# Rotary linear attention, output projection, layer norms and gated feed-forward

A Trainium2 kernel in Tile, and a series of changes to it. Each change is traced through the code, then its result is given.

The first phase walks 128 slots of token block, head group and pair. It leaves attention numerators, denominators and reciprocals in DRAM tiles. The second completes the output projection, whose tile 0 is multiplied at the end of the first, applies a layer norm to 32 token tiles, and starts the feed-forward transform. The feed-forward runs 32 up-projection iterations of seven block products each and writes `hop_d`, and the down loop walks `order` over eight units and seven products. Operands are split by `hilo` into high and low float32r parts for TensorE. Tile derives the waits, slots are shared by tag, and `d1` takes over the bytes of the closed `g1`. An instruction given to `tc.keep_in_program_order` stays behind the instruction written last before it on the same engine, while other ready work may move.

## The inputs

The reference program's inputs, by name, type and shape:

~~~text
L0_attn_x: float32 [1, 4096, 512]
L0_attn_Wq: float32 [2048, 512]
L0_attn_Wk: float32 [512, 512]
L0_attn_Wv: float32 [512, 512]
L0_attn_Wo: float32 [512, 2048]
L0_ffn_SU_ug: float32 [512]
L0_ffn_SU_dp: float32 [2048]
L0_ffn_Wscale_ug: float32 [4096]
L0_ffn_Wscale_dp: float32 [512]
L0_ffn_W_up: float32 [2048, 512]
L0_ffn_W_gate: float32 [2048, 512]
L0_ffn_W_down: float32 [512, 2048]
~~~

## The kernel

This version passes the check below. Parts that the changes do not touch are left out, as marked.

~~~python
from contextlib import ExitStack
import numpy as np
import concourse.bass as bass
import concourse.tile as tile
from concourse import mybir
from concourse._compat import with_exitstack
F32 = mybir.dt.float32
F32R = mybir.dt.float32r
I32 = mybir.dt.int32
AF = mybir.ActivationFunctionType
ALU = mybir.AluOpType
AX = mybir.AxisListType
PSUM = bass.MemoryType.PSUM
DRAM = bass.MemoryType.DRAM
NTOK, DM, NH, KVH, HD, INTER = 4096, 512, 16, 4, 128, 2048
TB = 256
NB = NTOK // TB
EPS_DEN = 1e-6
EPS_LN = 1e-5
QA = 5
SA = 1
TAIL = 4
LAG = 1
def rsqrt_small(nc, pool, v, tag):
    n = v.shape[1]
    y = pool.tile([128, n], F32, tag=tag + "y", name=tag + "y")
    a = pool.tile([128, n], F32, tag=tag + "a", name=tag + "a")
    nc.scalar.activation(a, v, AF.Sqrt)
    nc.vector.reciprocal(y, a)
    nc.vector.tensor_tensor(a, y, y, ALU.mult)
    nc.vector.tensor_tensor(a, a, v, ALU.mult)
    nc.vector.tensor_scalar(a, a, -0.5, 1.5, ALU.mult, ALU.add)
    nc.vector.tensor_tensor(y, y, a, ALU.mult)
    return y
# ... lines 35 to 40 left out
):
    nc = tc.nc
    V, S, G, T = nc.vector, nc.scalar, nc.gpsimd, nc.tensor
    def dma(dst, src, pin=False):
        if dst.dtype == F32R:
            dst = dst.bitcast(F32)
        if src.dtype == F32R:
            src = src.bitcast(F32)
        i = nc.sync.dma_start(dst, src)
        if pin:
            tc.keep_in_program_order(i)
    cpool = ctx.enter_context(tc.tile_pool(name="cpool", bufs=1))
    wres = ctx.enter_context(tc.tile_pool(name="wres", bufs=28))
    praw = ctx.enter_context(tc.tile_pool(name="praw", bufs=3))
    pout = ctx.enter_context(tc.tile_pool(name="pout", bufs=3))
    dram = ctx.enter_context(tc.tile_pool(name="dram", bufs=1, space=DRAM))
    num_d = [dram.tile([128, KVH, 512], F32, name=f"num_d{t}") for t in range(32)]
    den_d = [dram.tile([KVH, 4, 2, 64], F32, name=f"den_d{t}") for t in range(32)]
    rec_d = [dram.tile([2048], F32, name=f"rec_d{t}") for t in range(32)]
    y_d = [dram.tile([128, DM], F32, name=f"y_d{t}") for t in range(32)]
    xs_d = [dram.tile([128, 2, 1024], F32, name=f"xs_d{b}") for b in range(NB)]
    yq_d = [[dram.tile([128, 2, 512], F32, name=f"yq_d{f}_{k}") for k in range(7)] for f in range(4)]
    was_d = [{k: dram.tile([128, 512], F32, name=f"was_d{p}{k}") for k in ("S1", "S2", "S3", "S4")} for p in range(8)]
    hop_d = [dram.tile([7, 2, 128, 8, 256], F32, name=f"hop_d{f}") for f in range(4)]
    wdop_d = [dram.tile([128, 8, 256], F32, name=f"wdop_d{k}") for k in range(7)]
    idt = cpool.tile([128, 128], F32, name="idt")
    rowm_s = cpool.tile([128, 1], F32, name="rowm_s")
    selr = cpool.tile([128, 4, 4], F32R, name="selr")
    sel32 = cpool.tile([128, 16], F32, name="sel32")
    first = []
    def pin(i):
        tc.keep_in_program_order(i)
    def load_raw(src):
        pool, tag = first.pop(0) if first else (praw, "raw")
        raw = pool.tile([128, 512], F32, tag=tag, name="raw")
        dma(raw, src)
        return raw
    def hilo(hi, lo, src, eng=V, pinned=False):
        i = S.activation(hi, src, AF.Copy)
        j = eng.tensor_tensor(lo, src, hi.bitcast(F32), ALU.subtract)
        if pinned:
            pin(i)
            pin(j)
    def load_w(src, pool=wres, eng=V, raw=None, **kw):
        raw = load_raw(src) if raw is None else raw
        hi, lo = (pool.tile([128, 512], F32R, tag="w", name=n, **kw) for n in ("wh", "wl"))
        hilo(hi, lo, raw, eng)
        return hi, lo
    WO = {}
    RAW0 = {}
    WR = {}
    def wo_raw(h, raw):
        WR[h] = raw
        dma(raw, wo[h], True)
    def wo_split(eng, *hs):
        for h in hs:
            if h < NH - 4:
                hi, lo = (wres.tile([128, 512], F32R, tag="w", name=x) for x in ("wh", "wl"))
            else:
                w = late["p"].tile([128, 2, 512], F32R, tag="wx", name="wx", bufs=4)
                hi, lo = w[:, 0], w[:, 1]
            hilo(hi, lo, WR.pop(h), eng, True)
            WO[h] = (hi, lo)
    late = {}
    def recip_load(b):
        dn = pout.tile([128, 2, 16], F32, tag="dn", name="dn", bufs=2)
        for j in range(2):
            dma(dn[:, j], den_d[2 * b + j].rearrange("g h c q -> (g h c q)").rearrange("(p n) -> p n", p=128), True)
        return b, dn
    def recip(b, dn):
        pin(V.reciprocal(dn, dn))
        for j in range(2):
            dma(rec_d[2 * b + j].rearrange("(p n) -> p n", p=128), dn[:, j])
    cur = {}
    RB = {}
    def pre_rb(k):
        if k < 128:
            pool, m = (late["p"], 3) if k < 6 or (k - 8) % 5 < 3 else (late["c2"], 2)
            RB[k] = pool.tile([128, 512], F32, tag="rb", name="rb", bufs=m)
            dma(RB[k], rec_d[k // 4][k % 4 * 512:k % 4 * 512 + 512].partition_broadcast(128), k < 10)
    def pre_yp(t):
        if t % 2 == 0:
            cur["yp"] = (late["c2"].tile([128, 2, DM], F32, tag="yp", name="yp", bufs=2) if t // 2 % 3 else
                         late["p"].tile([128, 2, DM], F32, tag="yp", name="yp", bufs=1))
        cur.setdefault(t, {})["yp"] = cur["yp"]
        dma(cur["yp"][:, t % 2], x_n[t * 128:(t + 1) * 128])
    def pre(t):
        if 5 <= t <= 13 and t % 2:
            if t > 5:
                recip(*cur["dn"])
            if t < 13:
                cur["dn"] = recip_load(NB - 4 + (t - 5) // 2)
        cur[t] = dict(nt=late["p"].tile([128, 16, 128], F32, tag="nt", name="nt", bufs=2))
        dma(cur[t]["nt"], num_d[t].rearrange("p g n -> p (g n)"), t < 3)
        pre_yp(t)
    def wo_tile(t, ps, after=None, gs=range(KVH)):
        i = 12 * gs[0]
        for g in gs:
            oh, ol = cur[t][g]
            for h in range(4):
                wh, wl = WO[4 * g + h]
                for l, r in ((oh, wh), (oh, wl), (ol, wh)):
                    T.matmul(ps, l[:, h], r, start=i == 0, stop=i == 47)
                    i += 1
            if after is not None:
                after(g)
    with ExitStack() as es:
        early = ExitStack()
        pe = early.enter_context(tc.tile_pool(name="ae", bufs=2, side="right"))
        p1 = es.enter_context(tc.tile_pool(name="a1", bufs=1))
        p2 = es.enter_context(tc.tile_pool(name="a2", bufs=2))
        p3 = es.enter_context(tc.tile_pool(name="a3", bufs=3))
        pmm = es.enter_context(tc.tile_pool(name="pmm", bufs=3, space=PSUM))
        psc = es.enter_context(tc.tile_pool(name="psc", bufs=1, space=PSUM))
        pnum = es.enter_context(tc.tile_pool(name="pnum", bufs=2, space=PSUM))
        pden = es.enter_context(tc.tile_pool(name="pden", bufs=1, space=PSUM))
        pst = es.enter_context(tc.tile_pool(name="pst", bufs=1, space=PSUM))
        ones4 = p1.tile([128, 4], F32, name="ones4")
        G.memset(ones4, 1.0)
        neg1 = p1.tile([128, 1], F32, name="neg1")
        G.memset(neg1, -1.0)
        warm = wres.tile([128, 256], F32R, tag="w", name="warm")
        V.tensor_copy(warm, ones4[:, 0:1].to_broadcast([128, 256]))
        ps_warm = pmm.tile([128, 256], F32, tag="mm", name="ps_warm")
        for i in range(15):
            T.matmul(ps_warm, warm[:, 0:128], warm, start=i == 0, stop=i == 14)
        W = {}
        blk = {}
        def weights_v(s, j):
            W["v", s, j] = load_w(wv[s, :, j * 512:(j + 1) * 512], raw=RAW0.pop(("v", s, j), None))
        def weights_k(s, g):
            W["k", s, g] = load_w(wk[2 * s + g], raw=RAW0.pop(("k", s, g), None))
        def weights_q(s, g):
            for h in range(4):
                W["q", s, g, h] = load_w(wq[8 * s + 4 * g + h], raw=RAW0.pop(("q", s, g, h), None),
                                         eng=G if h % 2 else V)
        def load_x(n):
            b = n % NB
            hi = pe.tile([128, 4, 256], F32R, tag="xh", name="xh")
            lo = pe.tile([128, 4, 256], F32R, tag="xl", name="xl")
# ... lines 181 to 194 left out
            if csb is None:
                csb = pe.tile([128, 2, 256], F32, tag="csb", name="csb")
                dma(csb, cs[b])
            blk[n] = dict(xh=hi, xl=lo, csb=csb)
        def proj_v(n):
            s, b = divmod(n, NB)
            B = blk[n]
            ps = pmm.tile([128, 2, 256], F32, tag="mm", name="ps_v")
# ... lines 203 to 210 left out
            v32 = pe.tile([128, 2, 256], F32, tag="v32", name="v32")
            S.activation(v32, ps, AF.Copy)
            vhl = p1.tile([128, 2, 2, 256], F32R, tag="vhl", name="vhl")
# ... lines 214 to 216 left out
            vd = p2.tile([128, 2, 4, 256], F32R, tag="vd", name="vd")
# ... lines 218 to 221 left out
            vs = p1.tile([128, 2, 256], F32, tag="vs", name="vs")
# ... lines 223 to 229 left out
        def rope(ps, csb, f, stay=False):
            cosb = csb[:, 0:1].to_broadcast([128, 2, 256])
            sinb = csb[:, 1:2].to_broadcast([128, 2, 256])
            sw = pe.tile([128, 2, 256], F32, tag="sw", name="sw", bufs=3)
# ... lines 234 to 238 left out
            x1 = ps if stay else pe.tile([128, 2, 256], F32, tag="x1", name="x1", bufs=3)
# ... lines 240 to 245 left out
        def proj(n, keys):
            B = blk[n]
            ps = pmm.tile([128, 2, 256], F32, tag="mm", name="ps_qk")
            for j, key in enumerate(keys):
                i = 0
                for k in range(4):
                    for wa, xa in ((0, "xh"), (0, "xl"), (1, "xh")):
                        T.matmul(ps[:, j], W[key][wa][:, k * 128:(k + 1) * 128], B[xa][:, k],
                                 start=i == 0, stop=i == 11)
                        i += 1
            return ps
        def proj_k(n):
            s, b = divmod(n, NB)
            B = blk[n]
            ps = proj(n, [("k", s, 0), ("k", s, 1)])
            kft = pe.tile([128, 2, 320], F32, tag="kft", name="kft")
# ... lines 262 to 266 left out
            khl = p2.tile([128, 2, 4, 2, 64], F32R, tag="khl", name="khl")
# ... lines 268 to 272 left out
            z = p2.tile([128, 2, 4], F32, tag="z", name="z")
            dz = p2.tile([128, 2, 4], F32, tag="dz", name="dz")
# ... lines 275 to 281 left out
        def nat_k(n):
            B = blk[n]
            kft = B["kft"]
            pt = pst.tile([128, 2, 2, 128], F32, tag="st", name="pt")
            for g in range(2):
                for j in range(2):
                    T.transpose(pt[:, g, j], kft[:, g, 1 + 128 * j:129 + 128 * j], idt)
            kfn = p1.tile([128, 2, 2, 128], F32, tag="kfn", name="kfn")
            S.activation(kfn, pt, AF.Copy)
            B["kfn"] = kfn
            B["S"] = []
        def state(n, g):
            s, b = divmod(n, NB)
            B = blk[n]
            ps = pst.tile([128, 4, 128], F32, tag="st", name="ps_s")
# ... lines 297 to 300 left out
            s32 = p3.tile([128, 4, 128], F32, tag="s32", name="s32")
# ... lines 302 to 310 left out
            sh = p3.tile([128, 4, 128], F32R, tag="sh", name="sh")
            sl = p3.tile([128, 4, 128], F32R, tag="sl", name="sl")
# ... lines 313 to 317 left out
        def proj_q(j):
            n, g, hp = j // 4, j // 2 % 2, j % 2
            s, b = divmod(n, NB)
            B = blk[n]
            ps = proj(n, [("q", s, g, 2 * hp), ("q", s, g, 2 * hp + 1)])
            f = yield from rope(ps, B["csb"], None, hp == 1)
            if hp == 0:
                B["q", g] = tuple(p3.tile([128, 4, 256], F32R, tag=t, name=t, bufs=4) for t in ("qh", "ql"))
            qh, ql = (a[:, 2 * hp:2 * hp + 2] for a in B["q", g])
            S.activation(qh, f, AF.Copy)
            yield
            V.tensor_tensor(ql, f, qh.bitcast(F32), ALU.subtract)
        def scores(j):
            n, g, p = slots[j]
            B = blk[n]
            qh, ql = B["q", g]
            pool, tag = (pmm, "mm") if j >= NQ - TAIL and j % 2 else (psc, "sc")
            ps = pool.tile([128, 2, 256], F32, tag=tag, name="ps_sc")
# ... lines 336 to 342 left out
            am = p2.tile([64, 512], F32, tag="am", name="am")
            A = p3.tile([128, 2, 256], F32R, tag="A", name="A", bufs=4)
# ... lines 345 to 355 left out
        def av(n, g, p):
            s, b = divmod(n, NB)
            B = blk[n]
            A = B.pop(("A", g, p))
# ... lines 360 to 362 left out
            if p == 0:
                B["den", g] = pden.tile([4, 256], F32, tag="den", name="ps_den")
            den = B["den", g]
            ps = pnum.tile([128, 2, 256], F32, tag="num", name="ps_num")
# ... lines 367 to 375 left out
            num = p3.tile([128, 4, 2, 64], F32, tag="num", name="num")
# ... lines 377 to 379 left out
            if p == 1:
                ds = pout.tile([4, 256], F32, tag="ds", name="ds", bufs=2)
# ... lines 382 to 385 left out
        def wcomb(p):
            r = {}
            for it in range(2):
                for kh in range(2):
                    x = wres.tile([128, 2, 2, 128], F32, tag="w", name="wsum")
# ... lines 391 to 394 left out
            for key, o, a, b, op in (("S3", (0, 0), (0, 0), (1, 0), ALU.subtract), ("S1", (1, 0), (1, 0), (1, 1), ALU.add),
                                     ("S2", (1, 1), (0, 0), (1, 1), ALU.subtract), ("S4", (0, 1), (0, 1), (1, 1), ALU.add)):
                pin(G.tensor_tensor(r[o], r[a], r[b], op))
                yield
                yield
                dma(was_d[p][key], r[o].rearrange("p u k m -> p (u k m)"), True)
        def wcomb_all():
            for p in range(8):
                yield from wcomb(p)
                yield
                yield
        O0 = {}
        def o_load(g, hi, lo):
            if g < 2:
                nt = praw.tile([128, 512], F32, tag="raw", name="nt0")
                dma(nt, num_d[0][:, g], True)
                rb = praw.tile([128, 512], F32, tag="raw", name="rb0")
                dma(rb, rec_d[0][g * 512:(g + 1) * 512].partition_broadcast(128), True)
            else:
                nt = ntx[:, g]
                dma(nt, num_d[0][:, g], True)
                pre_rb(g)
                rb = RB.pop(g)
            O0[g] = (hi, lo, nt, rb)
        def o_mul(g, eng=G):
            pin(eng.tensor_tensor(O0[g][3], O0[g][2], O0[g][3], ALU.mult))
        def o_split(g, eng):
            hi, lo, nt, rb = O0[g]
            if hi is None:
                hi, lo = (wres.tile([128, 4, 128], F32R, tag="w", name=x) for x in ("oh0", "ol0"))
            hilo(hi, lo, rb.rearrange("p (h n) -> p h n", h=4), eng, True)
            cur.setdefault(g // 4, {})[g % 4] = (hi, lo)
        N = 2 * NB
        slots = [(n, g, p) for n in range(N) for g in range(2) for p in range(2)]
        NQ = len(slots)
        first.extend([(praw, "raw")] * 3 + [(p3, t) for t in ("num", "s32", "sh", "sl") for _ in range(3)])
        def early_raw(key, src):
            RAW0[key] = load_raw(src)
        for j in range(2):
            early_raw(("x", 0, j), x_t[0, :, j * 512:(j + 1) * 512])
# ... lines 435 to 438 left out
        RAW0["cs"] = pe.tile([128, 2, 256], F32, tag="csb", name="csb")
# ... lines 440 to 454 left out
        def go(gen):
            if gen is not None:
                next(gen, None)
        def run(gen):
            for _ in gen:
                pass
# ... lines 461 to 482 left out
        for i, (n, g, p) in enumerate(slots):
# ... lines 484 to 551 left out
            elif i == 113:
                o_load(1, *(wres.tile([128, 4, 128], F32R, tag="w", name=x) for x in ("oh0", "ol0")))
# ... lines 554 to 557 left out
            elif i == 118:
                for h in range(3):
                    wo_raw(h, praw.tile([128, 512], F32, tag="raw", name="woraw"))
            elif i == 119:
                for x in ("xh", "xl"):
                    x = pe.tile([128, 4, 256], F32, tag=x, name="woraw").rearrange("p a b -> p (a b)")
                    wo_raw(len(WR), x[:, 0:512])
                    wo_raw(len(WR), x[:, 512:1024])
            elif i == 121:
                wo_split(G, 0, 1)
                wo_split(V, 2)
                for h in range(7, 10):
                    wo_raw(h, praw.tile([128, 512], F32, tag="raw", name="woraw"))
            elif i == 122:
                wo_split(G, 3, 4)
                wo_split(V, 5)
                o2 = [p3.tile([128, 2, 4, 128], F32R, tag=t, name=t, bufs=4) for t in ("qh", "ql")]
            elif i == 123:
                wo_split(G, 6)
                early.close()
                late["s"] = ExitStack()
                late["p"] = late["s"].enter_context(tc.tile_pool(name="cl", bufs=2, side="right", reuse_waits="tile"))
                ntx = late["p"].tile([128, 4, 512], F32, tag="nt", name="ntx", bufs=2)
                for y in range(2):
                    o_load(2 + y, o2[0][:, y], o2[1][:, y])
                x = p2.tile([128, 4, 512], F32, tag="vd", name="woraw")
                for h in range(10, 14):
                    wo_raw(h, x[:, h - 10])
                for h in range(14, 16):
                    wo_raw(h, ntx[:, h - 14])
                pre_rb(4)
                pre_yp(0)
                pre(1)
            elif i == 124:
                wo_split(G, 7)
                wo_split(V, 8)
            elif i == 125:
                o_mul(2, V)
                wo_split(G, 9)
                o_mul(3, V)
            elif i == 126:
                o_split(2, V)
                o_split(3, V)
                pre_rb(5)
                wo_split(G, 10)
            if sl == (1, 1):
                if "dn" in cur:
                    recip(*cur.pop("dn"))
                if NB + LAG <= n < N - 4 + LAG:
                    cur["dn"] = recip_load(n - NB - LAG)
                blk.pop(n - 1, None)
        wo_split(V, 11)
        wo_split(G, 12)
        wo_split(V, 13)
        wo_split(G, 15)
        wo_split(V, 14)
        O0[4] = (*(p3.tile([128, 4, 128], F32R, tag=x, name=x) for x in ("sh", "sl")),
                 cur[1]["nt"][:, 0:4].rearrange("p h n -> p (h n)"), RB.pop(4))
        o_mul(4)
        o_split(4, V)
        ps0 = pmm.tile([128, DM], F32, tag="mm", name="ps_w0")
        wo_tile(0, ps0)
        pin(V.tensor_tensor(cur[0]["yp"][:, 0], ps0, cur[0]["yp"][:, 0], ALU.add))
    mid = ctx.enter_context(tc.tile_pool(name="mid", bufs=1, reuse_waits="tile"))
    sut = mid.tile([128, 4], F32, name="sut")
    wsc = mid.tile([128, 2, 16], F32, name="wsc")
    had32 = mid.tile([128, 128], F32, name="had32")
    hadr = mid.tile([128, 128], F32R, name="hadr")
    sudp = mid.tile([128, 16], F32, name="sudp")
    wsdp = mid.tile([128, DM], F32, name="wsdp")
    yop = ctx.enter_context(tc.tile_pool(name="yop", bufs=16, reuse_waits="tile"))
    def ytile(shape, dt, name):
        return yop.tile(list(shape), dt, tag="yo", name=name)
    def xtile(shape, dt, name):
        return late["x"].tile(list(shape), dt, tag="x4", name=name)
    def layer_norm(pool, xs, tag):
        n = len(xs)
        bs = pool.tile([128, n, 6], F32, tag="bs", name="bs")
        mv = pool.tile([128, n, 2], F32, tag="mv", name="mv")
        vv = pool.tile([128, n], F32, tag="vv", name="vv")
        nb = pool.tile([128, n], F32, tag="nb", name="nb")
# ... lines 639 to 646 left out
    SEQ = ("a", "c", "a", "b", "a", "a", "b")
    WKEY = ("A11", "A12", "S2", "S1", "S3", "A22", "S4")
    YKEY = ("B11", "B21", "T2", "T1", "T3", "T4", "B22")
    def front(i, y2, spool, ptr, phd, alloc):
        f, c = divmod(i, 4)
        d = alloc[1]([128, 2, 4, 128], F32, "fd")
        for e in range(2):
# ... lines 654 to 667 left out
            odd = spool.tile([128, 2, 128], F32, tag="odd", name="odd", bufs=1)
# ... lines 669 to 675 left out
        G.tensor_tensor(q[:, 1], d[:, :, 0:2], d[:, :, 2:4], ALU.subtract)
        def put(key, x):
            dma(yq_d[f][YKEY.index(key)][:, :, c * 128:(c + 1) * 128], x)
        yield
# ... lines 680 to 692 left out
    def yload(f, s):
        raw = (xtile if f else ytile)([128, 2, 512], F32, "yraw")
        dma(raw, yq_d[f][s])
        return raw
    def ysplit(s, raw):
        hi, lo = (ytile([128, 2, 512], F32R, n) for n in ("yoh", "yol"))
        if YKEY[s] == "T3":
            S.activation(hi, raw, AF.Copy, scale=-2.0)
            V.scalar_tensor_tensor(lo, raw, -2.0, hi.bitcast(F32), ALU.mult, ALU.subtract)
        else:
            hilo(hi, lo, raw)
        return hi, lo
    def step(g, n=1):
        for _ in range(n):
            if g is not None:
                next(g, None)
    YOPS = {}
    RAW, AOP = {}, {}
    def aload(n, s, x):
        p, key = n % 8, WKEY[s]
        if key[0] == "A":
            it, kh = 2 * p + (key[1] == "2"), key[2] == "2"
            dma(x, wug[it].rearrange("p (u k m) -> p u k m", u=2, k=4)[:, :, 2 * kh:2 * kh + 2])
        else:
            dma(x, was_d[p][key].rearrange("p (u k m) -> p u k m", u=2, k=2))
        RAW[n, s] = x
    def asplit(n, s):
        hi, lo = (wres.tile([128, 2, 2, 128], F32R, tag="w", name=x) for x in ("woh", "wol"))
        hilo(hi, lo, RAW.pop((n, s)))
        AOP[n, s] = (hi, lo)
    with ExitStack() as es:
        p2 = late["c2"] = es.enter_context(tc.tile_pool(name="c2", bufs=2, reuse_waits="tile"))
        pfd = es.enter_context(tc.tile_pool(name="pfd", bufs=1, space=PSUM, reuse_waits="tile"))
        pon = es.enter_context(tc.tile_pool(name="pon", bufs=2, space=PSUM, reuse_waits="tile"))
        pwo = es.enter_context(tc.tile_pool(name="pwo", bufs=3, space=PSUM, reuse_waits="tile"))
        def norm_o(t, g):
            c = cur[t]
            rb = RB.pop(4 * t + g).rearrange("p (h n) -> p h n", h=4)
            if g % 2 == 0:
                o32 = pon.tile([128, 4, 128], F32, tag="on", name="ps_on")
                i = V.tensor_tensor(o32, c["nt"][:, 4 * g:4 * g + 4], rb, ALU.mult)
            else:
                o32 = p2.tile([128, 4, 128], F32, tag="o32", name="o32")
                i = G.tensor_tensor(o32, c["nt"][:, 4 * g:4 * g + 4], rb, ALU.mult)
            hi, lo = (p2.tile([128, 4, 128], F32R, tag="o", name=n, bufs=8) for n in ("oh", "ol"))
            if t == 1:
                pin(i)
            hilo(hi, lo, o32, V, t == 1)
            c[g] = (hi, lo)
        pre_rb(6)
        pre_rb(7)
        def constants():
            dma(sut, su_ug, True)
            dma(had32, had, True)
            dma(wsc, ws_ug, True)
            dma(sudp, su_dp, True)
            dma(wsdp, ws_dp.partition_broadcast(128), True)
            yield
            pin(V.tensor_copy(hadr, had32))
            yield
            V.tensor_scalar(wsdp, wsdp, float(1.0 / np.sqrt(np.float32(INTER))), None, ALU.mult)
            V.tensor_scalar(wsc, wsc, float(1.0 / np.sqrt(np.float32(DM))), None, ALU.mult)
            V.tensor_tensor(wsc[:, 0], wsc[:, 0], sudp, ALU.mult)
        dq = [(q, j) for qq in range(4) for q in (qq, qq + 4) for j in range(2)]
        draws = []
        def draw_next():
            if dq:
                q, j = dq.pop(0)
                raw = praw.tile([128, 8, 64], F32, tag="raw", name="draw")
                dma(raw, wd[q][:, 8 * j:8 * j + 8], len(dq) > 12)
                draws.append(raw)
        def prep_down(qq):
            res = []
            for q in (qq, qq + 4):
                hl = []
                for j in range(2):
                    raw = draws.pop(0)
                    draw_next()
                    x = ytile([128, 2, 8, 64], F32R, "dhl")
                    hilo(x[:, 0], x[:, 1], raw)
                    hl.append(x)
                    yield
                a = ytile([128, 16, 64], F32, "dba")
                for j in range(2):
                    ps = pfd.tile([128, 8, 64], F32, tag="fd", name="ps_fd")
                    T.matmul(ps, hadr, hl[j][:, 0], start=True, stop=False)
                    T.matmul(ps, hadr, hl[j][:, 1], start=False, stop=True)
                    V.tensor_tensor(a[:, 8 * j:8 * j + 8], ps,
                                    wsdp[:, None, q * 64:(q + 1) * 64].to_broadcast([128, 8, 64]), ALU.mult)
                    yield
                for stp in range(4):
                    w = 1 << stp
                    b = ytile([128, 16, 64], F32, "dbb")
                    aa = a.rearrange("p (n r w) d -> p n r w d", r=2, w=w)
                    bb = b.rearrange("p (n r w) d -> p n r w d", r=2, w=w)
                    for r, op in ((0, ALU.add), (1, ALU.subtract)):
                        G.tensor_tensor(bb[:, :, r], aa[:, :, 0], aa[:, :, 1], op)
                    a = b
                    yield
                res.append(a)
            b11, b21 = (res[0].rearrange("p (i r) d -> p i r d", r=2)[:, :, r] for r in range(2))
            b12, b22 = (res[1].rearrange("p (i r) d -> p i r d", r=2)[:, :, r] for r in range(2))
            tt = [ytile([128, 2, 8, 64], F32, "dt") for _ in range(2)]
            B = {"B11": b11, "B21": b21, "B22": b22, "T3": tt[0][:, 0], "T1": tt[0][:, 1],
                 "T2": tt[1][:, 0], "T4": tt[1][:, 1]}
            fn = {"T3": (b22, b12, ALU.subtract), "T1": (b12, b11, ALU.subtract),
                  "T2": (B["T1"], b22, ALU.subtract), "T4": (B["T2"], b21, ALU.add)}
            for key in ("B11", "B21", "B22", "T3", "T1", "T2", "T4"):
                if key in fn:
                    G.tensor_tensor(B[key], *fn[key])
                dma(wdop_d[YKEY.index(key)][:, :, qq * 64:(qq + 1) * 64], B[key])
                if key in fn:
                    yield
        def prep_all():
            for qq in range(4):
                yield from prep_down(qq)
        def wo_front(i, y2):
            yield from front(i, y2, p2, lambda s, n: pfd.tile(s, F32, tag="tr", name=n),
                             lambda s, n: pfd.tile(s, F32, tag="hd", name=n), (ytile, ytile))
# ... lines 812 to 815 left out
        for t in range(32):
            if t + 2 < 32:
                pre(t + 2)
            def after(g):
                if t == 31:
                    for s in (2 * g, 2 * g + 1):
                        if s < 7:
                            asplit(0, s)
                if t + 1 < 32:
                    if t + g:
                        norm_o(t + 1, g)
                    pre_rb(4 * t + g + 8)
            yp = cur[t]["yp"]
            if t:
                ps = pwo.tile([128, DM], F32, tag="wo", name="ps_wo")
                wo_tile(t, ps, after)
                V.tensor_tensor(yp[:, t % 2], ps, yp[:, t % 2], ALU.add)
            else:
                for g in range(KVH):
# ... lines 835 to 837 left out
            if t < 3:
                next(gc, None)
            cur.pop(t)
            if t % 2:
                layer_norm(p2, [yp[:, 0], yp[:, 1]], "r1")
                ylast = yp
                if t < 24:
                    fr.append(wo_front(t // 2, [yp[:, 0], yp[:, 1]]))
            if t % 2 == 0 and t or t == 31:
                for j in range(2):
                    dma(y_d[t - t % 2 - 2 * (t < 31) + j], ylast[:, j])
# ... lines 849 to 856 left out
            if 24 <= t < 31:
                YOPS[t - 24] = ysplit(t - 24, yraws.pop(0))
            if 23 <= t < 30:
                yraws.append(yload(0, t - 23))
            if t >= 29 and t < 31:
                x = late["p"].tile([128, 16, 128], F32, tag="nt", name="araw0", bufs=2)
# ... lines 863 to 866 left out
    pgu = ctx.enter_context(tc.tile_pool(name="pgu", bufs=2, space=PSUM, reuse_waits="tile"))
    rp = ctx.enter_context(tc.tile_pool(name="rp", bufs=10, reuse_waits="tile"))
    late["x"] = ctx.enter_context(tc.tile_pool(name="xp", bufs=2, reuse_waits="tile"))
    BW = [None] * 7
    HR, HOP, YN, bank = {}, {}, {}, {}
    units = [(f, jp) for f in range(4) for jp in range(2)]
    def h_load(n, s):
        f, jp = units[n]
        HR[n, s] = []
        for qd in range(4):
            raw = rp.tile([128, 2, 256], F32, tag="ar", name="hraw")
            dma(raw, hop_d[f][s, jp, :, 2 * qd:2 * qd + 2])
            HR[n, s].append(raw)
    def load_b(s):
        RAW["b", s] = []
        for j in range(4):
            x = rp.tile([128, 2, 256], F32, tag="ar", name="braw")
            dma(x, wdop_d[s][:, 2 * j:2 * j + 2])
            RAW["b", s].append(x)
    def split_b(s):
        raw = RAW.pop(("b", s))
        ops = [[], []]
        for j in range(2):
            hl = [wres.tile([128, 2, 256], F32R, tag="w", name=x) for x in ("wdh", "wdl")]
            hilo(*hl, raw[j])
            for l in range(2):
                ops[l] += [hl[l][:, 0], hl[l][:, 1]]
        hl = [ytile([128, 4, 256], F32R, x) for x in ("wdzh", "wdzl")]
        for j in range(2):
            hilo(hl[0][:, 2 * j:2 * j + 2], hl[1][:, 2 * j:2 * j + 2], raw[2 + j], G if j else V)
        for l in range(2):
            ops[l] += [hl[l][:, r] for r in range(4)]
        BW[s] = ops
    def y_load(n, half, pool=None):
        f, jp = units[n]
        y = pool.tile([128, 2, 512], F32, tag="yn", name="yres") if half else xtile([128, 2, 512], F32, "yres")
        for j in range(2):
            dma(y[:, j], y_d[8 * f + 2 * (2 * jp + j) + half])
        YN[n, half] = y
    def halves(xs):
        return [x[:, 2 * k:2 * k + 2] for x in xs for k in range(2)]
    def h_split_x(n, his, los):
        HOP[n, 0] = []
        for qd, raw in enumerate(HR.pop((n, 0))):
            hi, lo = his[qd], los[qd]
            hilo(hi, lo, raw, G if qd == 3 else V)
            HOP[n, 0].append((hi, lo))
    with ExitStack() as es:
        pa = es.enter_context(tc.tile_pool(name="g1", bufs=1, reuse_waits="tile"))
        def utile(name):
            return pa.tile([128, 512], F32, tag="u", name=name, bufs=16)
        def araw(name):
            return rp.tile([128, 2, 2, 128], F32, tag="ar", name=name)
        def ff_front(i):
            y2 = []
            for e in range(2):
                y = praw.tile([128, 512], F32, tag="raw", name="y_nat")
                dma(y, y_d[2 * i + e])
                y2.append(y)
            yield
            yield from front(i, y2, pa, lambda s, n: pgu.tile(s, F32, tag="a", name=n, bufs=4),
                             lambda s, n: pgu.tile(s, F32, tag="a", name=n, bufs=4), (ytile, xtile))
        for s in range(7):
            aload(1, s, araw("A"))
        NS = 32
        yraw, late_puts = [], []
        fr = None
        for n in range(NS):
            f, p = divmod(n, 8)
            bank, sv, c = {}, {}, {}
            def emit(u, q, x):
                if u == 1:
                    S.activation(x, x, AF.Silu)
                    c["g", q] = x
                else:
                    G.tensor_tensor(x, x, c.pop(("g", q)), ALU.mult)
                    c["h", q] = x
# ... lines 944 to 947 left out
            for s, tag in enumerate(SEQ):
# ... lines 949 to 951 left out
                for u in (1, 0):
                    if first:
                        bank[tag, u] = pgu.tile([128, 512], F32, tag=tag, name="ps_" + tag, bufs=4 if tag == "a" else 2)
# ... lines 955 to 963 left out
                    if s in (0, 2, 4):
                        x = pa.tile([128, 512], F32, tag="sv", name="sv", bufs=6)
# ... lines 966 to 989 left out
                if p == 7:
# ... lines 991 to 994 left out
                    elif s == 0:
                        hx = [praw.tile([128, 2, 256], F32R, tag="raw", name="hxh") for _ in range(3)]
                        hx.append(wres.tile([128, 2, 256], F32R, tag="w", name="hxh"))
# ... lines 998 to 1002 left out
                    elif s == 2:
                        split_b(0)
                        load_b(1)
                    elif s == 3:
                        h_split_x(1, halves(hy[2:4]), halves(hy[4:6]))
                        load_b(2)
                    elif s == 4:
                        split_b(1)
                        h_load(0, 1)
                elif n == NS - 2:
                    if s == 4:
                        h_load(0, 0)
                    elif s == 6:
                        load_b(0)
                step(fr)
            if p == 6 and f < 3:
                yraw = [yload(f + 1, 0), yload(f + 1, 1)]
            YOPS.update(new)
            H = {"A11": c["h", 0], "A12": c["h", 2], "A21": c["h", 1], "A22": c["h", 3]}
            def put(key, f=f, p=p, H=H):
                dma(hop_d[f][WKEY.index(key)].rearrange("j p i t -> p j i t")[:, :, p],
                    H[key].rearrange("p (j t) -> p j t", j=2))
            late_puts = [lambda k=k, put=put: put(k) for k in ("A11", "A12", "A22", "S1", "S3", "S2", "S4")]
            for key, x0, x1, op in (("S1", "A21", "A22", ALU.add), ("S3", "A11", "A21", ALU.subtract),
                                    ("S2", "S3", "A22", ALU.subtract), ("S4", "A12", "S2", ALU.add)):
                H[key] = utile("h" + key)
                G.tensor_tensor(H[key], H[x0], H[x1], op)
    with ExitStack() as es:
        pd = es.enter_context(tc.tile_pool(name="d1", bufs=2, reuse_waits="tile"))
        order = [(n, s) for s in range(7) for n in range(2)]
        order += [(n, s) for n in range(2, len(units)) for s in range(7)]
        for n in range(3, len(units)):
            order.remove((n, 0))
            order.insert(order.index((n - 1, 5)), (n, 0))
        def h_split(n, s):
            HOP[n, s] = []
            for qd, raw in enumerate(HR.pop((n, s))):
                hi, lo = (pd.tile([128, 2, 256], F32R, tag="ad", name=x, bufs=19) for x in ("hah", "hal"))
                hilo(hi, lo, raw, G if qd == 1 or (qd == 3 and s % 2) else V)
                HOP[n, s].append((hi, lo))
        def finish(n, half):
            f, jp = units[n]
            y = YN[n, half]
            layer_norm(pd, [y[:, 0], y[:, 1]], "r2")
            for j in range(2):
                t = 8 * f + 2 * (2 * jp + j) + half
                dma(out[t * 128:(t + 1) * 128], y[:, j])
        def finish_last(n, j, y, ps, bs):
            f, jp = units[n]
            t = 8 * f + 2 * (2 * jp + j)
            V.tensor_tensor(y[:, 256:512], ps, y[:, 256:512], ALU.add)
            V.bn_stats(bs[:, 1], y[:, 256:512])
            mv = pd.tile([128, 2], F32, tag="mv2", name="mv2")
            vv = pd.tile([128, 1], F32, tag="vv2", name="vv2")
            nb = pd.tile([128, 1], F32, tag="nb2", name="nb2")
            V.bn_aggr(mv, bs)
            V.tensor_scalar(vv, mv[:, 1:2], EPS_LN, None, ALU.add)
            rs = rsqrt_small(nc, pd, vv, "r3")
            V.scalar_tensor_tensor(nb, mv[:, 0:1], -1.0, rs, ALU.mult, ALU.mult)
            S.activation(y[:, 0:256], y[:, 0:256], AF.Identity, bias=nb, scale=rs)
            V.tensor_scalar(y[:, 256:512], y[:, 256:512], rs, nb, ALU.mult, ALU.add)
            dma(out[t * 128:(t + 1) * 128], y)
        todo = None
        for idx, (n, s) in enumerate(order):
            if 0 < idx and idx + 1 < len(order):
                h_split(*order[idx + 1])
            if n == 0 and s + 2 < 7:
                split_b(s + 2)
            if 0 < idx and idx + 2 < len(order):
                h_load(*order[idx + 2])
            if n == 1 and s + 3 < 7:
                load_b(s + 3)
            for put in late_puts[:3]:
                put()
            late_puts = late_puts[3:]
            if s == 1 and n < 2:
                y_load(n, 1, pd)
            if s == 6 and n == 1:
                y_load(2, 1, pd)
                y_load(2, 0)
            elif s == 3 and 1 < n < len(units) - 1:
                y_load(n + 1, 0)
                y_load(n + 1, 1, pd)
            tag = SEQ[s]
            first = SEQ.index(tag) == s
            if first:
                bank[n, tag] = pgu.tile([128, 2, 256], F32, tag=tag, name="ps_d" + tag, bufs=4 if tag == "a" else 2)
            ps = bank[n, tag]
            ops = HOP.pop((n, s))
            last = idx == len(order) - 1
            y0, y1 = YN[n, 0], YN.get((n, 1))
            if last:
                bs = pd.tile([128, 2, 2, 6], F32, tag="bs2", name="bs2", bufs=1)
# ... lines 1096 to 1111 left out
            def acc(y, cols, src):
                V.tensor_tensor(y[:, :, cols], src, y[:, :, cols], ALU.add)
# ... lines 1114 to 1131 left out
def _layout(inp):
# ... lines 1133 to 1159 left out
    arr["sel"] = c(np.tile(np.eye(4, dtype=f).reshape(1, 16), (128, 1)))
# ... lines 1161 to 1164 left out
_ORDER = ["x_t", "x_n", "wq", "wk", "wv", "wo", "su_ug", "su_dp", "ws_ug", "ws_dp", "wug", "wd",
          "cs", "ident", "had", "sel", "rowm"]
def kernel(**inputs):
# ... lines 1168 to 1172 left out
    for name in _ORDER:
        a = np.ascontiguousarray(lay[name])
        arrays[f"in_{name}_dram"] = a
        args.append(nc.dram_tensor(f"in_{name}_dram", a.shape, mybir.dt.from_np(a.dtype), kind="ExternalInput").ap())
    args.append(nc.dram_tensor("out_0_dram", (NTOK, DM), F32, kind="ExternalOutput").ap())
# ... lines 1178 to 1182 left out
~~~

## The check

Each version is built for the chip and then run in the instruction-level simulator with its race detector on. The run must end, and the outputs must be finite and agree with the reference within bounds. A version can fail by a data race (a PSUM bank conflict among them), a semaphore race, a deadlock, NaN or inf, wrong values, a read of memory that it has not written, or a refusal by the build. The simulator fills memory that was never written with NaN and refuses most reads of bytes that still belong to an earlier tile. Tile gives a tile its slot at its first write; tiles of one tag take their slots in the order in which the code first writes them, while other ready work may be reordered; a deadlock over slots is found when the kernel is built.

## Change 1, to the kernel above

~~~diff
--- before.py
+++ after.py
@@ -117,7 +117,7 @@
         if k < 128:
             pool, m = (late["p"], 3) if k < 6 or (k - 8) % 5 < 3 else (late["c2"], 2)
             RB[k] = pool.tile([128, 512], F32, tag="rb", name="rb", bufs=m)
-            dma(RB[k], rec_d[k // 4][k % 4 * 512:k % 4 * 512 + 512].partition_broadcast(128), k < 10)
+            dma(RB[k], rec_d[k // 4][k % 4 * 512:k % 4 * 512 + 512].partition_broadcast(128), k < 7)
     def pre_yp(t):
         if t % 2 == 0:
             cur["yp"] = (late["c2"].tile([128, 2, DM], F32, tag="yp", name="yp", bufs=2) if t // 2 % 3 else
@@ -416,14 +416,14 @@
                 pre_rb(g)
                 rb = RB.pop(g)
             O0[g] = (hi, lo, nt, rb)
-        def o_mul(g, eng=G):
-            pin(eng.tensor_tensor(O0[g][3], O0[g][2], O0[g][3], ALU.mult))
+        def o_mul(g):
+            pin(G.tensor_tensor(O0[g][3], O0[g][2], O0[g][3], ALU.mult))
         def o_split(g, eng):
             hi, lo, nt, rb = O0[g]
             if hi is None:
                 hi, lo = (wres.tile([128, 4, 128], F32R, tag="w", name=x) for x in ("oh0", "ol0"))
             hilo(hi, lo, rb.rearrange("p (h n) -> p h n", h=4), eng, True)
-            cur.setdefault(g // 4, {})[g % 4] = (hi, lo)
+            cur.setdefault(0, {})[g] = (hi, lo)
         N = 2 * NB
         slots = [(n, g, p) for n in range(N) for g in range(2) for p in range(2)]
         NQ = len(slots)
@@ -592,13 +592,10 @@
                 wo_split(G, 7)
                 wo_split(V, 8)
             elif i == 125:
-                o_mul(2, V)
+                o_mul(2)
                 wo_split(G, 9)
-                o_mul(3, V)
+                o_mul(3)
             elif i == 126:
-                o_split(2, V)
-                o_split(3, V)
-                pre_rb(5)
                 wo_split(G, 10)
             if sl == (1, 1):
                 if "dn" in cur:
@@ -606,18 +603,16 @@
                 if NB + LAG <= n < N - 4 + LAG:
                     cur["dn"] = recip_load(n - NB - LAG)
                 blk.pop(n - 1, None)
+        o_split(2, V)
+        pre_rb(5)
+        o_split(3, V)
         wo_split(V, 11)
         wo_split(G, 12)
-        wo_split(V, 13)
+        wo_split(V, 13, 14)
         wo_split(G, 15)
-        wo_split(V, 14)
-        O0[4] = (*(p3.tile([128, 4, 128], F32R, tag=x, name=x) for x in ("sh", "sl")),
-                 cur[1]["nt"][:, 0:4].rearrange("p h n -> p (h n)"), RB.pop(4))
-        o_mul(4)
-        o_split(4, V)
         ps0 = pmm.tile([128, DM], F32, tag="mm", name="ps_w0")
         wo_tile(0, ps0)
-        pin(V.tensor_tensor(cur[0]["yp"][:, 0], ps0, cur[0]["yp"][:, 0], ALU.add))
+        V.tensor_tensor(cur[0]["yp"][:, 0], ps0, cur[0]["yp"][:, 0], ALU.add)
     mid = ctx.enter_context(tc.tile_pool(name="mid", bufs=1, reuse_waits="tile"))
     sut = mid.tile([128, 4], F32, name="sut")
     wsc = mid.tile([128, 2, 16], F32, name="wsc")
@@ -759,7 +754,7 @@
             if dq:
                 q, j = dq.pop(0)
                 raw = praw.tile([128, 8, 64], F32, tag="raw", name="draw")
-                dma(raw, wd[q][:, 8 * j:8 * j + 8], len(dq) > 12)
+                dma(raw, wd[q][:, 8 * j:8 * j + 8])
                 draws.append(raw)
         def prep_down(qq):
             res = []
@@ -822,8 +817,7 @@
                         if s < 7:
                             asplit(0, s)
                 if t + 1 < 32:
-                    if t + g:
-                        norm_o(t + 1, g)
+                    norm_o(t + 1, g)
                     pre_rb(4 * t + g + 8)
             yp = cur[t]["yp"]
             if t:
@@ -1034,10 +1028,17 @@
         for n in range(3, len(units)):
             order.remove((n, 0))
             order.insert(order.index((n - 1, 5)), (n, 0))
+        ORD = [*range(8), 9, 15, 16, 10, 11, 12, 14, 17, 8, 13, 18]
+        for i in range(19):
+            pd.tile([128, 2, 256], F32R, tag=f"ad{i}", name="slot", bufs=1)
+        nad = [0]
+        def adtile(name):
+            nad[0] += 1
+            return pd.tile([128, 2, 256], F32R, tag=f"ad{ORD[(nad[0] - 1) % 19]}", name=name, bufs=1)
         def h_split(n, s):
             HOP[n, s] = []
             for qd, raw in enumerate(HR.pop((n, s))):
-                hi, lo = (pd.tile([128, 2, 256], F32R, tag="ad", name=x, bufs=19) for x in ("hah", "hal"))
+                hi, lo = (adtile(x) for x in ("hah", "hal"))
                 hilo(hi, lo, raw, G if qd == 1 or (qd == 3 and s % 2) else V)
                 HOP[n, s].append((hi, lo))
         def finish(n, half):
@@ -1075,7 +1076,7 @@
             for put in late_puts[:3]:
                 put()
             late_puts = late_puts[3:]
-            if s == 1 and n < 2:
+            if s == 2 and n < 2:
                 y_load(n, 1, pd)
             if s == 6 and n == 1:
                 y_load(2, 1, pd)
~~~

It moves tile 1's group 0 normalization into `norm_o`, reorders the tail splits, drops several pins, gives `h_split` nineteen one-buffer `ad` tags rotated by `ORD`, and delays `y_load`. Two things are to be checked: whether each `ad` tag's previous tile is fully read without waiting on later work, and whether `RB[4]`, `RB[5]` and `cur[1][0]` are filled before their readers within the `rb` slots.

`ORD` holds each number from 0 to 18 once, and the `name="slot"` tiles are never written, so they take no slot. Each `h_split` takes eight tags, and a tag comes back nineteen tiles later. The tiles replaced for position k of `order` are therefore the last three of position k-3 and the first five of position k-2. Position k is split at `idx` k-1, after `HOP.pop` has handed both older sets to their own steps. All former readers lie earlier, and positions k-1 and k together use 16 of 19.

`late["p"]` has three `rb` slots, first taken by k 2, 3 and 4. `pre_rb(5)` is written after `o_split(2, V)`, the last reader of k 2, so its slot comes from earlier work. `norm_o(1, 0)` and `norm_o(1, 1)` pop `RB[4]` and `RB[5]` after both loads. `pre(1)` has created `cur[1]`, `norm_o` fills `cur[1][0]`, and `wo_tile` reads it at t 1. Tile 1's four pairs fill the eight `o` slots, and `norm_o(2, g)` follows the matmuls that release group g.

Verdict: it passes the check.

Result: the version passed the check.

## Change 2, on top of change 1

~~~diff
--- before.py
+++ after.py
@@ -117,7 +117,7 @@
         if k < 128:
             pool, m = (late["p"], 3) if k < 6 or (k - 8) % 5 < 3 else (late["c2"], 2)
             RB[k] = pool.tile([128, 512], F32, tag="rb", name="rb", bufs=m)
-            dma(RB[k], rec_d[k // 4][k % 4 * 512:k % 4 * 512 + 512].partition_broadcast(128), k < 7)
+            dma(RB[k], rec_d[k // 4][k % 4 * 512:k % 4 * 512 + 512].partition_broadcast(128), k < 10)
     def pre_yp(t):
         if t % 2 == 0:
             cur["yp"] = (late["c2"].tile([128, 2, DM], F32, tag="yp", name="yp", bufs=2) if t // 2 % 3 else
@@ -893,7 +893,10 @@
         BW[s] = ops
     def y_load(n, half, pool=None):
         f, jp = units[n]
-        y = pool.tile([128, 2, 512], F32, tag="yn", name="yres") if half else xtile([128, 2, 512], F32, "yres")
+        if n == 2:
+            y = ytile([128, 2, 512], F32, "yres")
+        else:
+            y = pool.tile([128, 2, 512], F32, tag="yn", name="yres") if half else xtile([128, 2, 512], F32, "yres")
         for j in range(2):
             dma(y[:, j], y_d[8 * f + 2 * (2 * jp + j) + half])
         YN[n, half] = y
~~~

It pins the `pre_rb` loads up to `k` 9 and takes both residual tiles of unit 2 from `ytile` instead of `pd` and `xtile`. Two things are to be checked: whether the sixteen `yo` slots hold both `yres` tiles beside every `wdzh` and `wdzl` tile still in use, and whether each pinned `rb` load gets its slot without needing a later pinned instruction.

`yop` has `bufs=16`. Each `split_b` takes two of those slots, `wdzh` and `wdzl`, and `BW` keeps them for all seven products because every unit uses them: 14 slots. The call `split_b(6)` falls at n 0, s 4. Both tiles of unit 2 are requested later, at `s == 6 and n == 1`, which makes 16. No further `ytile` is requested in the down loop, since units 3 to 7 use `xtile` and `pd`. The older `yo` tiles are taken in the projection and up-projection phases, and their readers are written before that request at `idx` 13, so the count closes exactly.

For the `rb` loads, k 6 and 7 give (k - 8) % 5 of 3 and 4 and take the two fresh slots of `late["c2"]`. The values k 8 and 9 go to `late["p"]`, after k 2, 3, 4 and 5. `o_split(2, V)` frees the slot for 5 and `o_split(3, V)` the one for 8. The multiply in `norm_o(1, 0)`, written before `pre_rb(8)`, frees the one for 9. Every release comes from work written before the pinned load that needs it.

Verdict: it passes the check.

Result: the version passed the check.

## Change 3, on top of change 2

~~~diff
--- before.py
+++ after.py
@@ -117,7 +117,7 @@
         if k < 128:
             pool, m = (late["p"], 3) if k < 6 or (k - 8) % 5 < 3 else (late["c2"], 2)
             RB[k] = pool.tile([128, 512], F32, tag="rb", name="rb", bufs=m)
-            dma(RB[k], rec_d[k // 4][k % 4 * 512:k % 4 * 512 + 512].partition_broadcast(128), k < 10)
+            dma(RB[k], rec_d[k // 4][k % 4 * 512:k % 4 * 512 + 512].partition_broadcast(128), k < 7)
     def pre_yp(t):
         if t % 2 == 0:
             cur["yp"] = (late["c2"].tile([128, 2, DM], F32, tag="yp", name="yp", bufs=2) if t // 2 % 3 else
@@ -864,12 +864,12 @@
     BW = [None] * 7
     HR, HOP, YN, bank = {}, {}, {}, {}
     units = [(f, jp) for f in range(4) for jp in range(2)]
-    def h_load(n, s):
+    def h_load(n, s, pinned=False):
         f, jp = units[n]
         HR[n, s] = []
         for qd in range(4):
             raw = rp.tile([128, 2, 256], F32, tag="ar", name="hraw")
-            dma(raw, hop_d[f][s, jp, :, 2 * qd:2 * qd + 2])
+            dma(raw, hop_d[f][s, jp, :, 2 * qd:2 * qd + 2], pinned)
             HR[n, s].append(raw)
     def load_b(s):
         RAW["b", s] = []
@@ -898,7 +898,7 @@
         else:
             y = pool.tile([128, 2, 512], F32, tag="yn", name="yres") if half else xtile([128, 2, 512], F32, "yres")
         for j in range(2):
-            dma(y[:, j], y_d[8 * f + 2 * (2 * jp + j) + half])
+            dma(y[:, j], y_d[8 * f + 2 * (2 * jp + j) + half], half and n < 2)
         YN[n, half] = y
     def halves(xs):
         return [x[:, 2 * k:2 * k + 2] for x in xs for k in range(2)]
@@ -1016,9 +1016,9 @@
                 yraw = [yload(f + 1, 0), yload(f + 1, 1)]
             YOPS.update(new)
             H = {"A11": c["h", 0], "A12": c["h", 2], "A21": c["h", 1], "A22": c["h", 3]}
-            def put(key, f=f, p=p, H=H):
+            def put(key, n=n, f=f, p=p, H=H):
                 dma(hop_d[f][WKEY.index(key)].rearrange("j p i t -> p j i t")[:, :, p],
-                    H[key].rearrange("p (j t) -> p j t", j=2))
+                    H[key].rearrange("p (j t) -> p j t", j=2), n == NS - 1)
             late_puts = [lambda k=k, put=put: put(k) for k in ("A11", "A12", "A22", "S1", "S3", "S2", "S4")]
             for key, x0, x1, op in (("S1", "A21", "A22", ALU.add), ("S3", "A11", "A21", ALU.subtract),
                                     ("S2", "S3", "A22", ALU.subtract), ("S4", "A12", "S2", ALU.add)):
@@ -1073,7 +1073,7 @@
             if n == 0 and s + 2 < 7:
                 split_b(s + 2)
             if 0 < idx and idx + 2 < len(order):
-                h_load(*order[idx + 2])
+                h_load(*order[idx + 2], idx < 3)
             if n == 1 and s + 3 < 7:
                 load_b(s + 3)
             for put in late_puts[:3]:
~~~

It pins the last iteration's `hop_d` puts, the `h_load` calls at `idx` 1 and 2, and the second-half `y_load` of units 0 and 1, and unpins some `rb` loads. Two things are to be checked: whether the pinned `h_load` calls get `ar` slots without needing a put pinned after them, and whether each pinned `yn` load gets its bytes without needing later pinned work.

`ar` has ten slots. At `idx` 1 the four tiles of `load_b(2)` have been read by `split_b(2)` at `idx` 0, so only the four of (0, 1) remain and the pinned load of (1, 1) has room. That load is written after `h_split(*order[idx + 1])` of the same step, which splits (0, 1) into `ad` tiles on bytes of `g1`'s `u` tiles. S1, S3, S2 and S4 still own `u` tiles there. `late_puts[:3]` puts the first three at `idx` 1 and S4 at `idx` 2, and `n == NS - 1` pins all of them.

The circle closes: the split of (0, 1) waits for `u` bytes, those bytes wait for the puts, and the put of S4 stays on SP behind the pinned loads of (0, 2), which need `ar` slots that the split frees.

The pinned `yn` loads stand at `idx` 4 and 5, after the seventh put, and are not the first obstacle. Units 0 and 1 never finish, so their half-0 `yres` tiles keep both `x4` slots. `y_load(n + 1, 0)` at n 2, s 3 waits for a third. The build deadlocks.

Verdict: it deadlocks.

Result: the version deadlocked.

~~~text
DeadlockException: Deadlock detected!
Tile yres_25252 (needed by I-25253, InstDMACopy from kernel.py::49) is waiting for a slot of tag 'x4' of pool 'xp' (bufs=2); all of that tag's slots are held by yres_23585, yres_23588.
If the tiles on a line above must be live at the same time, raise bufs= for their tag or give some of them another tag.
  line 1182, in kernel: with tile.TileContext(nc, schedule_with_timeline_sim=True) as tc:
~~~

## Change 4, on top of change 2

~~~diff
--- before.py
+++ after.py
@@ -864,12 +864,12 @@
     BW = [None] * 7
     HR, HOP, YN, bank = {}, {}, {}, {}
     units = [(f, jp) for f in range(4) for jp in range(2)]
-    def h_load(n, s):
+    def h_load(n, s, pinned=False):
         f, jp = units[n]
         HR[n, s] = []
         for qd in range(4):
             raw = rp.tile([128, 2, 256], F32, tag="ar", name="hraw")
-            dma(raw, hop_d[f][s, jp, :, 2 * qd:2 * qd + 2])
+            dma(raw, hop_d[f][s, jp, :, 2 * qd:2 * qd + 2], pinned)
             HR[n, s].append(raw)
     def load_b(s):
         RAW["b", s] = []
@@ -1016,7 +1016,7 @@
                 yraw = [yload(f + 1, 0), yload(f + 1, 1)]
             YOPS.update(new)
             H = {"A11": c["h", 0], "A12": c["h", 2], "A21": c["h", 1], "A22": c["h", 3]}
-            def put(key, f=f, p=p, H=H):
+            def put(key, n=n, f=f, p=p, H=H):
                 dma(hop_d[f][WKEY.index(key)].rearrange("j p i t -> p j i t")[:, :, p],
                     H[key].rearrange("p (j t) -> p j t", j=2))
             late_puts = [lambda k=k, put=put: put(k) for k in ("A11", "A12", "A22", "S1", "S3", "S2", "S4")]
@@ -1073,7 +1073,7 @@
             if n == 0 and s + 2 < 7:
                 split_b(s + 2)
             if 0 < idx and idx + 2 < len(order):
-                h_load(*order[idx + 2])
+                h_load(*order[idx + 2], idx == 1)
             if n == 1 and s + 3 < 7:
                 load_b(s + 3)
             for put in late_puts[:3]:
~~~

It gives `h_load` a `pinned` argument, set only at `idx` 1, and adds an unused `n` parameter to `put`. Two things are to be checked: whether the pinned load of `(1, 1)` gets its four `ar` slots without waiting on anything ordered behind it, and whether the unpinned `late_puts` read their `H` tiles before `ad` tiles take over those bytes.

At `idx` 1, `order[idx + 2]` is (1, 1). In iteration `NS - 1`, `load_b(2)` and `h_load(0, 1)` take four `ar` slots each, out of ten. `split_b(2)` at `idx` 0 reads the first four and writes only `wres` and `yo` tiles, so six slots are free for the four pinned loads. `h_split` of (0, 1) is written just before those loads, and that split must be able to run.

Its `ad` tiles take bytes of `u` tiles that the `late_puts` of S1, S3, S2 and S4 read. The `H` tiles are all written by the end of iteration `NS - 1`. `put` calls `dma` without a third argument, so `pin` stays False, and `n` is not used in its body. A put needs no slot, writes `hop_d[3]`, and may run as soon as its tile is ready, ahead of the split. Tile's dependencies hold each `ad` write until the put has read the old bytes. The splits then run, and the pinned load reads `hop_d[0]`, which the last puts do not touch.

Verdict: it passes the check.

Result: the version passed the check.

## Change 5, on top of change 2

~~~diff
--- before.py
+++ after.py
@@ -117,7 +117,7 @@
         if k < 128:
             pool, m = (late["p"], 3) if k < 6 or (k - 8) % 5 < 3 else (late["c2"], 2)
             RB[k] = pool.tile([128, 512], F32, tag="rb", name="rb", bufs=m)
-            dma(RB[k], rec_d[k // 4][k % 4 * 512:k % 4 * 512 + 512].partition_broadcast(128), k < 10)
+            dma(RB[k], rec_d[k // 4][k % 4 * 512:k % 4 * 512 + 512].partition_broadcast(128), k < 7)
     def pre_yp(t):
         if t % 2 == 0:
             cur["yp"] = (late["c2"].tile([128, 2, DM], F32, tag="yp", name="yp", bufs=2) if t // 2 % 3 else
@@ -864,7 +864,7 @@
     BW = [None] * 7
     HR, HOP, YN, bank = {}, {}, {}, {}
     units = [(f, jp) for f in range(4) for jp in range(2)]
-    def h_load(n, s):
+    def h_load(n, s, pinned=False):
         f, jp = units[n]
         HR[n, s] = []
         for qd in range(4):
@@ -1016,9 +1016,9 @@
                 yraw = [yload(f + 1, 0), yload(f + 1, 1)]
             YOPS.update(new)
             H = {"A11": c["h", 0], "A12": c["h", 2], "A21": c["h", 1], "A22": c["h", 3]}
-            def put(key, f=f, p=p, H=H):
+            def put(key, n=n, f=f, p=p, H=H):
                 dma(hop_d[f][WKEY.index(key)].rearrange("j p i t -> p j i t")[:, :, p],
-                    H[key].rearrange("p (j t) -> p j t", j=2))
+                    H[key].rearrange("p (j t) -> p j t", j=2), n == NS - 1)
             late_puts = [lambda k=k, put=put: put(k) for k in ("A11", "A12", "A22", "S1", "S3", "S2", "S4")]
             for key, x0, x1, op in (("S1", "A21", "A22", ALU.add), ("S3", "A11", "A21", ALU.subtract),
                                     ("S2", "S3", "A22", ALU.subtract), ("S4", "A12", "S2", ALU.add)):
~~~

It pins the last iteration's seven `hop_d` puts, unpins the `rb` loads for `k` 7 to 9, and adds an unused `pinned` parameter to `h_load`. Two things are to be checked: whether each pinned put's `H` tile is written without needing a later put, and whether `ad` tiles that reuse the bytes of `u` tiles can wait for those puts without a cycle.

S1, S3, S2 and S4 are written by `G.tensor_tensor` at the end of iteration `NS - 1`, from `c["h", ...]` tiles and one another. None needs a put, and a put needs no slot, so the first three pass at `idx` 0.

`late_puts[:3]` places S1, S3 and S2 at `idx` 1 and S4 at `idx` 2. At `idx` 1 `h_split` of (0, 1) is written before them, and at `idx` 2 `h_split` of (1, 1) before S4. Both write `ad` tiles in `d1`, on bytes of `g1`'s `u` tiles. The pinned put of S4 may not pass the `h_load` of (0, 2), written before it on SP. The splits wait for the `u` bytes, the bytes wait for the puts, and that put waits behind loads that need `ar` slots which the splits free.

Unpinned loads run on until `ar` is full. Four tiles of (0, 1) and four of (1, 1) stay; `load_b(3)` passes through the last two slots as `split_b(3)` reads it; two tiles of (0, 2) then make ten, and its third waits. Units 0 and 1 never finish, so their `yres` tiles keep both `x4` slots from `y_load(3, 0)`. The build deadlocks.

Verdict: it deadlocks.

Result: the version deadlocked.

~~~text
DeadlockException: Deadlock detected!
Tile yres_25252 (needed by I-25253, InstDMACopy from kernel.py::49) is waiting for a slot of tag 'x4' of pool 'xp' (bufs=2); all of that tag's slots are held by yres_23585, yres_23588.
Tile hraw_23980 (needed by I-23981, InstDMACopy from kernel.py::49) is waiting for a slot of tag 'ar' of pool 'rp' (bufs=10); all of that tag's slots are held by hraw_23722, hraw_23724, hraw_23726, hraw_23728, hraw_23877, hraw_23879, hraw_23881, hraw_23883, hraw_23976, hraw_23978.
If the tiles on a line above must be live at the same time, raise bufs= for their tag or give some of them another tag.
  line 1182, in kernel: with tile.TileContext(nc, schedule_with_timeline_sim=True) as tc:
~~~

## Change 6, on top of change 2

~~~diff
--- before.py
+++ after.py
@@ -117,7 +117,7 @@
         if k < 128:
             pool, m = (late["p"], 3) if k < 6 or (k - 8) % 5 < 3 else (late["c2"], 2)
             RB[k] = pool.tile([128, 512], F32, tag="rb", name="rb", bufs=m)
-            dma(RB[k], rec_d[k // 4][k % 4 * 512:k % 4 * 512 + 512].partition_broadcast(128), k < 10)
+            dma(RB[k], rec_d[k // 4][k % 4 * 512:k % 4 * 512 + 512].partition_broadcast(128), k < 7)
     def pre_yp(t):
         if t % 2 == 0:
             cur["yp"] = (late["c2"].tile([128, 2, DM], F32, tag="yp", name="yp", bufs=2) if t // 2 % 3 else
@@ -864,12 +864,12 @@
     BW = [None] * 7
     HR, HOP, YN, bank = {}, {}, {}, {}
     units = [(f, jp) for f in range(4) for jp in range(2)]
-    def h_load(n, s):
+    def h_load(n, s, pinned=False):
         f, jp = units[n]
         HR[n, s] = []
         for qd in range(4):
             raw = rp.tile([128, 2, 256], F32, tag="ar", name="hraw")
-            dma(raw, hop_d[f][s, jp, :, 2 * qd:2 * qd + 2])
+            dma(raw, hop_d[f][s, jp, :, 2 * qd:2 * qd + 2], pinned)
             HR[n, s].append(raw)
     def load_b(s):
         RAW["b", s] = []
@@ -1016,7 +1016,7 @@
                 yraw = [yload(f + 1, 0), yload(f + 1, 1)]
             YOPS.update(new)
             H = {"A11": c["h", 0], "A12": c["h", 2], "A21": c["h", 1], "A22": c["h", 3]}
-            def put(key, f=f, p=p, H=H):
+            def put(key, n=n, f=f, p=p, H=H):
                 dma(hop_d[f][WKEY.index(key)].rearrange("j p i t -> p j i t")[:, :, p],
                     H[key].rearrange("p (j t) -> p j t", j=2))
             late_puts = [lambda k=k, put=put: put(k) for k in ("A11", "A12", "A22", "S1", "S3", "S2", "S4")]
@@ -1073,7 +1073,7 @@
             if n == 0 and s + 2 < 7:
                 split_b(s + 2)
             if 0 < idx and idx + 2 < len(order):
-                h_load(*order[idx + 2])
+                h_load(*order[idx + 2], idx == 1)
             if n == 1 and s + 3 < 7:
                 load_b(s + 3)
             for put in late_puts[:3]:
~~~

It pins the `h_load` issued at `idx` 1, unpins the `rb` loads for `k` 7 to 9, and adds an unused `n` parameter to `put`. Two things are to be checked: whether the pinned load's `ar` slots come free without work ordered behind that load, and whether the unpinned `rb` loads still reach `norm_o` through slots that are released in time.

The only pinned `h_load` is for (1, 1), at `idx` 1. Of the ten `ar` slots, `h_load(0, 1)` keeps four, and the four of `load_b(2)` are freed by `split_b(2)` at `idx` 0, which leaves six. The load is also written after `h_split` of (0, 1), whose `ad` tiles need bytes of `u` tiles that the late puts read. Those puts still call `dma` with `pin` False. Their `H` tiles are complete and they need no slot, so they can run ahead of the split. Nothing that must stay behind the pinned load is needed.

`rb` loads of one tag take slots in code order even when unpinned. In `late["c2"]`, k 6 and 7 take two fresh slots, read by `norm_o(1, 2)` and `norm_o(1, 3)`. In `late["p"]`, k 8 and 9 follow k 2, 3, 4 and 5 through three slots. `o_split(2, V)`, `o_split(3, V)` and the multiply in `norm_o(1, 0)` release k 2, 3 and 4, all before `pre_rb(9)` is written. `norm_o(2, 0)` and `norm_o(2, 1)` then pop k 8 and 9, with Tile ordering each multiply after its load.

Verdict: it passes the check.

Result: the version passed the check.

## Change 7, on top of change 2

~~~diff
--- before.py
+++ after.py
@@ -117,7 +117,7 @@
         if k < 128:
             pool, m = (late["p"], 3) if k < 6 or (k - 8) % 5 < 3 else (late["c2"], 2)
             RB[k] = pool.tile([128, 512], F32, tag="rb", name="rb", bufs=m)
-            dma(RB[k], rec_d[k // 4][k % 4 * 512:k % 4 * 512 + 512].partition_broadcast(128), k < 10)
+            dma(RB[k], rec_d[k // 4][k % 4 * 512:k % 4 * 512 + 512].partition_broadcast(128), k < 7)
     def pre_yp(t):
         if t % 2 == 0:
             cur["yp"] = (late["c2"].tile([128, 2, DM], F32, tag="yp", name="yp", bufs=2) if t // 2 % 3 else
@@ -864,12 +864,12 @@
     BW = [None] * 7
     HR, HOP, YN, bank = {}, {}, {}, {}
     units = [(f, jp) for f in range(4) for jp in range(2)]
-    def h_load(n, s):
+    def h_load(n, s, pinned=False):
         f, jp = units[n]
         HR[n, s] = []
         for qd in range(4):
             raw = rp.tile([128, 2, 256], F32, tag="ar", name="hraw")
-            dma(raw, hop_d[f][s, jp, :, 2 * qd:2 * qd + 2])
+            dma(raw, hop_d[f][s, jp, :, 2 * qd:2 * qd + 2], pinned)
             HR[n, s].append(raw)
     def load_b(s):
         RAW["b", s] = []
@@ -1016,9 +1016,9 @@
                 yraw = [yload(f + 1, 0), yload(f + 1, 1)]
             YOPS.update(new)
             H = {"A11": c["h", 0], "A12": c["h", 2], "A21": c["h", 1], "A22": c["h", 3]}
-            def put(key, f=f, p=p, H=H):
+            def put(key, n=n, f=f, p=p, H=H):
                 dma(hop_d[f][WKEY.index(key)].rearrange("j p i t -> p j i t")[:, :, p],
-                    H[key].rearrange("p (j t) -> p j t", j=2))
+                    H[key].rearrange("p (j t) -> p j t", j=2), n == NS - 1)
             late_puts = [lambda k=k, put=put: put(k) for k in ("A11", "A12", "A22", "S1", "S3", "S2", "S4")]
             for key, x0, x1, op in (("S1", "A21", "A22", ALU.add), ("S3", "A11", "A21", ALU.subtract),
                                     ("S2", "S3", "A22", ALU.subtract), ("S4", "A12", "S2", ALU.add)):
@@ -1070,12 +1070,12 @@
         for idx, (n, s) in enumerate(order):
             if 0 < idx and idx + 1 < len(order):
                 h_split(*order[idx + 1])
-            if n == 0 and s + 2 < 7:
-                split_b(s + 2)
+            if n == 0 and 0 < s and s + 2 < 7:
+                load_b(s + 2)
             if 0 < idx and idx + 2 < len(order):
                 h_load(*order[idx + 2])
-            if n == 1 and s + 3 < 7:
-                load_b(s + 3)
+            if n == 1 and s + 2 < 7:
+                split_b(s + 2)
             for put in late_puts[:3]:
                 put()
             late_puts = late_puts[3:]
~~~

It moves the remaining `load_b` calls to unit 0's steps and `split_b` calls to unit 1's, pins the last `hop_d` puts, and unpins some `rb` loads. Two things are to be checked: whether the ten `ar` slots serve the new order of `load_b`, `h_load` and splits without a cycle, and whether every `BW[s]` is set from its own `RAW` entry before unit 0 uses it.

Before the down loop `load_b(2)` and `h_load(0, 1)` hold eight of ten `ar` slots. At `idx` 1 the code writes `h_split` of (0, 1), `h_load` of (1, 1), `split_b(2)`, then the puts of S1, S3 and S2; S4 follows at `idx` 2. The split writes `ad` tiles on bytes of `g1`'s `u` tiles, which those four puts must first read. `n == NS - 1` pins the put of S4 behind the `h_load` of (0, 2), written before it on SP. The split waits for the bytes, the bytes wait for the puts, and that put waits behind loads that need `ar` slots which the split frees.

Unpinned work fills `ar`: `split_b(2)` frees four, (0, 1) and (1, 1) keep eight, and `load_b(3)` passes through the last two as `split_b(3)` reads it. Two tiles of (0, 2) then make ten, and its third waits.

`BW` is in order: `load_b(s + 2)` at unit 0 precedes `split_b(s + 2)` at unit 1 of the same s, and unit 0 needs it two products later. Units 0 and 1 never finish, so their half-0 `yres` tiles keep both `x4` slots and `y_load(3, 0)` waits too. The build deadlocks.

Verdict: it deadlocks.

Result: the version deadlocked.

~~~text
DeadlockException: Deadlock detected!
Tile yres_25252 (needed by I-25253, InstDMACopy from kernel.py::49) is waiting for a slot of tag 'x4' of pool 'xp' (bufs=2); all of that tag's slots are held by yres_23585, yres_23588.
Tile hraw_23966 (needed by I-23967, InstDMACopy from kernel.py::49) is waiting for a slot of tag 'ar' of pool 'rp' (bufs=10); all of that tag's slots are held by hraw_23722, hraw_23724, hraw_23726, hraw_23728, hraw_23863, hraw_23865, hraw_23867, hraw_23869, hraw_23962, hraw_23964.
If the tiles on a line above must be live at the same time, raise bufs= for their tag or give some of them another tag.
  line 1182, in kernel: with tile.TileContext(nc, schedule_with_timeline_sim=True) as tc:
~~~
